# A change to a kernel

A Trainium2 kernel in raw Bass. Each change is traced through the code before it is run; then its result is given, and at the end why.

## The inputs

From the reference program:

~~~python
kernel_name = 'mk_xattn_ffn_d4_seqx_r8_8cd1f0'
~~~

The reference program's inputs, by name, type and shape:

~~~text
x: float32 [16, 128, 256]
ctx_2048: float32 [16, 128, 256]
L0_xattn_encoding: float32 [2, 1, 1, 256, 8]
L0_xattn_Wq: float32 [128, 128]
L0_xattn_bq: float32 [128]
L0_xattn_Wk: float32 [128, 128]
L0_xattn_bk: float32 [128]
L0_xattn_Wv: float32 [128, 128]
L0_xattn_bv: float32 [128]
L0_xattn_Wm: float32 [128, 128]
L0_xattn_bm: float32 [128]
L0_ffn_w_fc: float32 [1024, 256]
L0_ffn_w_proj: float32 [256, 1024]
L1_ffn_gate_w: float32 [32, 256]
L1_ffn_w_gate_up: float32 [32, 256, 352]
L1_ffn_w_down: float32 [32, 176, 256]
L1_ffn_ws_gate_up: float32 [256, 704]
L1_ffn_ws_down: float32 [352, 256]
L2_xattn_Wq: float32 [256, 256]
L2_xattn_Wk: float32 [64, 256]
L2_xattn_Wv: float32 [64, 256]
L2_xattn_Wfc: float32 [256, 256]
L2_xattn_bfc: float32 [256]
L2_ffn_gate_w: float32 [8, 256]
L2_ffn_gate_b: float32 [8]
L2_ffn_W1: float32 [8, 128, 256]
L2_ffn_W2: float32 [8, 256, 128]
L2_ffn_W3: float32 [8, 128, 256]
L2_ffn_Ws1: float32 [128, 256]
L2_ffn_Ws2: float32 [256, 128]
L2_ffn_Ws3: float32 [128, 256]
L3_xattn_ln_w: float32 [256]
L3_xattn_ln_b: float32 [256]
L3_xattn_wq: float32 [2048, 256]
L3_xattn_wq_scale: float32 []
L3_xattn_q_in_scale: float32 [256]
L3_xattn_wqx: float32 [2048, 256]
L3_xattn_wqx_scale: float32 []
L3_xattn_qx_in_scale: float32 [256]
L3_xattn_wk: float32 [1024, 256]
L3_xattn_wk_scale: float32 []
L3_xattn_k_in_scale: float32 [256]
L3_xattn_wv: float32 [1024, 256]
L3_xattn_wv_scale: float32 []
L3_xattn_v_in_scale: float32 [256]
L3_xattn_w_kv_x: float32 [2048, 256]
L3_xattn_qln_w: float32 [128]
L3_xattn_qln_b: float32 [128]
L3_xattn_kln_w: float32 [128]
L3_xattn_kln_b: float32 [128]
L3_xattn_qxln_w: float32 [128]
L3_xattn_qxln_b: float32 [128]
L3_xattn_kxln_w: float32 [128]
L3_xattn_kxln_b: float32 [128]
L3_xattn_wproj: float32 [256, 4096]
L3_xattn_proj_w_scale: float32 []
L3_xattn_proj_in_scale: float32 []
L3_xattn_proj_smooth: float32 [4096]
L3_ffn_wg: float32 [32, 256]
L3_ffn_w1: float32 [32, 256, 96]
L3_ffn_v1: float32 [32, 256, 96]
L3_ffn_w2: float32 [32, 96, 256]
~~~

## The kernel

This version passes the check below. Parts that the changes do not touch are left out, as marked.

~~~python
from contextlib import ExitStack
import numpy as np
import concourse.bass as bass
from concourse import mybir
F32 = mybir.dt.float32
BF16 = mybir.dt.bfloat16
I32 = mybir.dt.int32
F32R = mybir.dt.float32r
ALU = mybir.AluOpType
ACT = mybir.ActivationFunctionType
AX = mybir.AxisListType
RMAX = bass.bass_isa.ReduceOp.absmax
B, S, D = 16, 128, 256
P = 128
T = B * S
# ... lines 16 to 27 left out
                def _(sp):
                    for s in self.sems:
                        sp.sem_clear(s)
        self.ctx.close()
    def sb(self, name, shape, dt=F32):
        return self.ctx.enter_context(self.nc.sbuf_tensor(f"{self.name}_{name}", shape, dt))
    def ps(self, name, shape, dt=F32):
        return self.ctx.enter_context(self.nc.psum_tensor(f"{self.name}_{name}", shape, dt))
    def sem(self, name):
        s = self.ctx.enter_context(self.nc.semaphore(f"{self.name}_{name}"))
        self.sems.append(s)
        return s
def wait(engine, sem, value):
    if isinstance(value, int) and value <= 0:
        return
    engine.wait_ge(sem, value)
def at_batch(b, k, c):
    if isinstance(b, int):
        return k * b + c
    i, q = b
    return i * (2 * k) + (k * q + c)
def index(b):
    if isinstance(b, int):
        return b
    i, q = b
    return i * 2 + q
def parity(b):
    return b % 2 if isinstance(b, int) else b[1] % 2
def cols(tile, b):
    if isinstance(b, int):
        return tile[:, b, :]
    return tile[:, bass.ds(index(b), 1), :].rearrange("p a n -> p (a n)")
def col(tile, b):
    if isinstance(b, int):
        return tile[:, b:b + 1]
    return tile[:, bass.ds(index(b), 1)]
def row_stats(nc, X, mean, rstd, name, n=D, loads=(), loads_in=None, twice=False):
# ... lines 65 to 75 left out
            def _(sp):
                for dst, src in loads:
                    sp.dma_start(dst, src).then_inc(loads_in, 16)
# ... lines 79 to 96 left out
            def _(pool):
                nc.gpsimd.memset(half[:, :], -0.5).then_inc(half_ready, 1)
                pool.wait_ge(half_ready, 1)
                pool.wait_ge(var_ready, 1)
                nc.gpsimd.tensor_tensor(rstd[:, :], var[:, :], half[:, :], ALU.pow)
QUERY_PARTS = [0, 1, 2, 0, 1, 0]
KEY_PARTS = [0, 0, 0, 1, 1, 2]
PARTS = 3
I16 = mybir.dt.int16
class Attention:
    WAVES_HELD = 6
    def __init__(self, nc, st, X, name, heads, width, n, halves, scale, lead, stacks, values):
        self.nc, self.st, self.X, self.name = nc, st, X, name
        self.HEADS, self.HD, self.N, self.C = heads, width, n, n // P
# ... lines 111 to 115 left out
        self.W = heads * self.C * n // 1024
        self.QUADS = self.W // 2
        self.scale = scale
# ... lines 119 to 123 left out
        N, C, G = self.N, self.C, self.G
        sb, sem = st.sb, st.sem
# ... lines 126 to 131 left out
        self.ident = sb("ident", [P, P])
# ... lines 133 to 143 left out
        self.on = sb("on", [P, 2, D])
        self.mean = sb("mean", [P, B])
        self.rstd = sb("rstd", [P, B])
# ... lines 147 to 159 left out
        self.high_ready = sem("high_ready")
# ... lines 161 to 168 left out
        self.turned = sem("turned")
# ... lines 170 to 183 left out
        self.added = sem("added")
# ... lines 185 to 289 left out
        rows = slice(0, 8 * self.TQ)
# ... lines 291 to 363 left out
        rows = 32 * self.G
# ... lines 365 to 385 left out
        rows = (8 if self.HALVES == 2 else PARTS) * self.TQ
# ... lines 387 to 404 left out
        rows = 4 * self.G
# ... lines 406 to 419 left out
def stage_l0_attention(nc, dram, X):
    with Stage(nc, "a0") as st:
        a = Attention(nc, st, X, "a0", heads=16, width=8, n=256, halves=2, scale=1.0 / float(np.sqrt(8.0)), lead=32,
                      stacks=3, values=4)
        W, LEAD, DONE = a.W, a.LEAD, a.DONE
        xn = st.sb("xn", [P, 2, D])
        turn = st.sb("turn", [P, 2, 2, 2, D])
        r = st.sb("r", [P, 2, 2, D])
        parts = st.sb("parts", [P, 2, PARTS, 2, D], BF16)
# ... lines 429 to 440 left out
        summed = st.sem("summed")
# ... lines 442 to 625 left out
def stage_l1_attention(nc, dram, X):
    with Stage(nc, "a1") as st:
        a = Attention(nc, st, X, "a1", heads=8, width=16, n=256, halves=1, scale=0.25, lead=16, stacks=4, values=5)
        W, LEAD, DONE = a.W, a.LEAD, a.DONE
        xn = st.sb("xn", [P, 2, D])
        rest = st.sb("rest", [P, 2, 2, D])
        parts = st.sb("parts", [P, 2, 2, PARTS, 2, D], BF16)
# ... lines 633 to 745 left out
def stage_l2_attention(nc, dram, X):
    with Stage(nc, "a2") as st:
        a = Attention(nc, st, X, "a2", heads=32, width=8, n=128, halves=2, scale=1.0 / float(np.sqrt(8.0)), lead=18,
                      stacks=4, values=5)
        W, LEAD, DONE = a.W, a.LEAD, a.DONE
        xn = st.sb("xn", [P, 2, D])
        xt = st.sb("xt", [P, 2, 2, P])
        r = st.sb("r", [P, 3, D])
        parts = st.sb("parts", [P, 2, PARTS, 3, D], BF16)
# ... lines 755 to 923 left out
def normalised_transposed(nc, dram, X, xnt, ident, gate, name, loads=(), loads_in=None, stats=None):
    with Stage(nc, name) as st:
        mean, rstd = stats or (st.sb("mean", [P, B]), st.sb("rstd", [P, B]))
        xs = st.sb("xs", [P, 2, 4, D])
# ... lines 928 to 930 left out
        turned = st.sem("turned")
# ... lines 932 to 934 left out
            def _(sp):
                sp.dma_start(ident[:, :], dram["ident"]).then_inc(ident_in, 16)
                tile, source, gate_in = gate
                sp.dma_start(tile[:, :, :], source).then_inc(gate_in, 16)
# ... lines 939 to 941 left out
            def _(dve):
                for b in range(B // 4):
                    wait(dve, turned, b - 1)
                    for u in range(4):
                        k = b * 4 + u
                        nc.vector.tensor_scalar(xs[:, b % 2, u, :], X[:, k, :], mean[:, k:k + 1], rstd[:, k:k + 1],
                                                ALU.subtract, ALU.mult).then_inc(rows_ready, 1)
# ... lines 949 to 960 left out
            def _(act):
                for b in range(B // 4):
                    act.wait_ge(turned, b + 1)
                    nc.scalar.copy(xnt[:, :, b * 512:b * 512 + 512], tp[:, b % 2, :, :]).then_inc(taken, 1)
def router_logits(nc, xnt, gate, n_experts, logits, name):
    with Stage(nc, name) as st:
        gw, _, gate_in = gate
# ... lines 968 to 971 left out
            def _(pe):
                pe.wait_ge(gate_in, 16)
                for b in range(B):
                    for c in range(2):
                        last = nc.tensor.matmul(lp[:, b, :], xnt[:, c, b * P:b * P + P], gw[:, c, :],
                                                start=(c == 0), stop=(c == 1))
                last.then_inc(logits_done, 1)
            @block.vector
            def _(dve):
                dve.wait_ge(logits_done, 1)
                nc.vector.tensor_copy(logits[:, :, :], lp[:, :, :])
# ... lines 983 to 999 left out
    src, step, turn = equal, 1, 0
# ... lines 1001 to 1005 left out
        src, step, turn = dst, 2 * step, 1 - turn
# ... lines 1007 to 1032 left out
def share_of_experts(nc, share, n_experts, ident, sharet, name):
    E = n_experts
    with Stage(nc, name) as st:
        first = st.sb("first", [P, B, E], BF16)
        second = st.sb("second", [P, B, E], BF16)
        rest = st.sb("rest", [P, B, E])
        parts = st.sb("parts", [P, B, P])
# ... lines 1040 to 1042 left out
        turned = st.sem("turned")
        with nc.Block() as block:
            @block.gpsimd
            def _(pool):
                nc.gpsimd.memset(parts[:, :, :], 0.0).then_inc(cleared, 1)
# ... lines 1048 to 1064 left out
            def _(pe):
                pe.wait_ge(parts_ready, 1)
                for b in range(B):
                    last = nc.tensor.transpose(tp[:, b * P:b * P + P], parts[:, b, :], ident[:, :])
                last.then_inc(turned, 1)
# ... lines 1070 to 1078 left out
        self.owner = st.sb("owner", [P, tiles, P], BF16) if owner else None
        self.x_high = st.sb("x_high", [P, 2, 2, 512], F32R)
        self.x_low = st.sb("x_low", [P, 2, 2, 512], F32R)
        self.w_in = st.sem("w_in")
# ... lines 1083 to 1091 left out
            silu = st.sb("silu", [P, 2, 512])
            gated = st.sb("gated", [P, 2, 512])
# ... lines 1094 to 1097 left out
            y_ps = st.ps("y_ps", [P, 4, 512])
# ... lines 1099 to 1107 left out
            silu_ready = st.sem("silu_ready")
            gated_ready = st.sem("gated_ready")
            hidden_ready = st.sem("hidden_ready")
            down_done = st.sem("down_done")
            added = st.sem("added")
# ... lines 1113 to 1116 left out
                def _(sp):
                    for t in range(R, L):
                        sp.wait_ge(w_low_ready, t - R + 1)
                        sp.dma_start(self.raw[:, t % R, :, :, :], self.w13[:, t, :, :, :]).then_inc(raw_in[t % R], 16)
# ... lines 1121 to 1164 left out
                    def down(tb, t):
                        pe.wait_ge(hidden_ready, tb * L + t + 1)
                        if t == 0:
                            wait(pe, added, tb)
                        for k in range(4):
                            last = nc.tensor.matmul(y_ps[:, k, 0:D], hidden[:, t % 2, k * P:k * P + P],
                                                    self.w2[:, t, :], start=(t == 0), stop=(t == L - 1))
                        last.then_inc(down_done, 1)
# ... lines 1173 to 1182 left out
                def _(act):
                    nc.scalar.copy(self.x_high[:, 0, :, :], xnt[:, :, rows(0)]).then_inc(x_high_ready, 1)
                    for tb in range(4):
                        for t in range(L):
                            act.wait_ge(gate_done, tb * L + t + 1)
                            wait(act, gated_ready, tb * L + max(t - 1, 0))
                            nc.scalar.activation(silu[:, t % 2, :], g_ps[:, :], ACT.Silu).then_inc(silu_ready, 1)
# ... lines 1190 to 1216 left out
def stage_l2_experts(nc, dram, X):
    E = 8
# ... lines 1219 to 1222 left out
        ident = st.sb("ident", [P, P])
# ... lines 1224 to 1237 left out
                def _(sp):
                    sp.dma_start(gb[:, :], dram["f2_gate_b"]).then_inc(gb_in, 16)
                @block.scalar
                def _(act):
                    on_act(act)
# ... lines 1243 to 1254 left out
def stage_l3_experts(nc, dram, X):
    E, K, F = 32, 8, 96
    with Stage(nc, "f3") as st:
# ... lines 1258 to 1260 left out
        ident = st.sb("ident", [P, P])
# ... lines 1262 to 1273 left out
                def _(act):
                    on_act(act)
# ... lines 1276 to 1300 left out
def stage_l0_ffn(nc, dram, X):
    HID = 4 * D
    OC = HID // P
    with Stage(nc, "f0") as st:
        mean, rstd = st.sb("mean", [P, B]), st.sb("rstd", [P, B])
# ... lines 1306 to 1312 left out
        scale = st.sb("scale", [P, 4])
        unscale = st.sb("unscale", [P, 4])
        out_scale = st.sb("out_scale", [P, 2])
        ident = st.sb("ident", [P, P])
        w_in = st.sem("w_in")
        row_stats(nc, X, mean, rstd, "f0s", loads=[(wfc[:, :], dram["f0_wfc"]), (wproj[:, :], dram["f0_wproj"]),
                                                   (ident[:, :], dram["ident"])], loads_in=w_in)
        with Stage(nc, "f0q") as qt:
# ... lines 1321 to 1331 left out
            turned = qt.sem("turned")
# ... lines 1333 to 1335 left out
                def _(pool):
                    pool.wait_ge(peak_ready, 1)
                    nc.gpsimd.partition_all_reduce(peak_all[:, 0:3], peak[:, 0:3], P, RMAX).then_inc(peak_known, 1)
# ... lines 1339 to 1388 left out
        with Stage(nc, "f0h") as ht:
# ... lines 1390 to 1394 left out
            with Stage(nc, "f0u") as ut:
# ... lines 1396 to 1398 left out
                with nc.Block() as block:
# ... lines 1400 to 1416 left out
                    def _(act):
                        with act.Fori(0, OC // 2) as i:
                            for u in range(2):
                                act.wait_ge(h_done, i * 2 + (u + 1))
                                nc.scalar.activation(hid[:, bass.ds(i * 2 + u, 1), :].rearrange("p a n -> p (a n)"),
                                                     h_ps[:, u, :], ACT.Relu, scale=out_scale[:, 0:1]).then_inc(h_taken, 1)
                    @block.vector
                    def _(dve):
                        with dve.Fori(0, OC) as i:
                            dve.wait_ge(h_taken, i + 1)
                            nc.vector.tensor_reduce(peaks[:, bass.ds(i, 1)], hid[:, bass.ds(i, 1), :], AX.XY, ALU.max)
            PAIRS = B // 2
            with Stage(nc, "f0d") as dt:
                y_ps = dt.ps("y_ps", [P, 2, 2, 512])
# ... lines 1431 to 1436 left out
                y_done = dt.sem("y_done")
                y_added = dt.sem("y_added")
                with nc.Block() as block:
                    @block.gpsimd
                    def _(pool):
                        pool.wait_ge(peak_ready, 1)
                        nc.gpsimd.partition_all_reduce(peak_all[:, 3:4], peak[:, 3:4], P, RMAX).then_inc(peak_known, 1)
                    @block.vector
                    def _(dve):
# ... lines 1446 to 1454 left out
                        def quantise(b):
# ... lines 1456 to 1463 left out
                            wait(dve, y_done, at_batch(b, 1, -1))
                            nc.vector.tensor_tensor(hid8[:, parity(b), :, :], h, m, ALU.subtract).then_inc(hid_ready, 1)
                            nc.vector.drain()
                        def add(b):
                            dve.wait_ge(y_done, at_batch(b, 1, 1))
# ... lines 1469 to 1483 left out
                    def _(act):
                        act.wait_ge(unscale_ready, 1)
                        def square(b):
# ... lines 1487 to 1490 left out
                            nc.scalar.activation(scaled[:, parity(b), :, :], h, ACT.Identity,
                                                 scale=unscale[:, 3:4]).then_inc(squared, 1)
# ... lines 1493 to 1495 left out
                    def _(pe):
                        def product(b):
# ... lines 1498 to 1504 left out
                            last.then_inc(y_done, 1)
# ... lines 1506 to 1510 left out
def lay_out_experts(v, a):
# ... lines 1512 to 1537 left out
    a["f3_w"] = packed(flat_units(v["L3_ffn_w1"]), flat_units(v["L3_ffn_v1"]), v["L3_ffn_w2"].reshape(-1, D))
    a["f3_owner"] = owners(32, 96)
    a["f1_gate"] = chunked(v["L1_ffn_gate_w"].T)
    gu = v["L1_ffn_w_gate_up"].reshape(32, 2, P, 352).transpose(2, 0, 1, 3).reshape(P, 32, 704)
    down = np.zeros((P, 32, 2, D), np.float32)
    down[:88] = v["L1_ffn_w_down"].reshape(32, 2, 88, D).transpose(2, 0, 1, 3)
    a["f1_w"] = np.concatenate([gu, down.reshape(P, 32, 512)], 2)
# ... lines 1545 to 1547 left out
    a["f1_before"] = (token[:, None] < token[None, :]).astype(np.float32)
    a["f1_ones"] = np.ones((P, P), np.float32)
    a["f1_places"] = np.broadcast_to(np.arange(1, CAPACITY + 1, dtype=np.float32), (P, CAPACITY))
    place = np.full((P, 1), -1.0, np.float32)
    owner = np.zeros((P, 16, P), np.float32)
    for u in range(2):
        place[64 * u:64 * u + CAPACITY, 0] = np.arange(1, CAPACITY + 1)
# ... lines 1555 to 1566 stand in the diff
        mean, rstd = st.sb("mean", [P, B]), st.sb("rstd", [P, B])
        place1 = st.sb("place1", [P, B, E])
# ... lines 1569 to 1576 stand in the diff
        with Stage(nc, "f1r") as rt:
            logits = rt.sb("logits", [P, B, E])
            probs = rt.sb("probs", [P, B, E])
            chosen = rt.sb("chosen", [P, B, E])
            group_top = rt.sb("group_top", [P, B, G])
            keep = rt.sb("keep", [P, B, G])
            before = rt.sb("before", [P, P])
# ... lines 1584 to 1586 left out
            earlier = rt.ps("earlier", [P, B, E])
            sums = rt.ps("sums", [P, B, E])
            turned = rt.ps("turned", [E, T])
# ... lines 1590 to 1595 left out
            router_logits(nc, xnt, gate, E, logits, "f1g")
            with nc.Block() as block:
                on_act, on_dve = softmax_rows(nc, block, logits, probs, E, rt, "sm")
                @block.sync
# ... lines 1600 to 1605 stand in the diff
                @block.scalar
                def _(act):
                    on_act(act)
                @block.vector
                def _(dve):
# ... lines 1611 to 1615 left out
                    v.tensor_tensor(grouped, grouped, keep[:, :, :].unsqueeze(3).broadcast_to([P, B, G, E // G]),
# ... lines 1617 to 1625 left out
                    src, step, turn = totals[0], 1, 1
                    while step < B:
# ... lines 1628 to 1631 left out
                        src, step, turn = dst, 2 * step, 1 - turn
# ... lines 1633 to 1637 left out
                    v.scalar_tensor_tensor(place1[:, :, :], place1[:, :, :], 1.0, valid[:, :, :], ALU.add, ALU.mult)
                    v.scalar_tensor_tensor(weight[:, :, :], probs[:, :, :], SCALE, valid[:, :, :],
# ... lines 1640 to 1643 left out
                    v.tensor_copy(placet[0:E, :], turned[:, :])
                @block.tensor
                def _(pe):
# ... lines 1647 to 1650 left out
                                     start=True, stop=True)
                    nc.tensor.matmul(sums[:, :, :].rearrange("p b e -> p (b e)"), ones[:, :], flat,
                                     start=True, stop=True).then_inc(counted, 1)
                    pe.wait_ge(places_ready, 1)
# ... lines 1655 to 1831 stand in the diff
                with nc.Block() as block:
                    @block.sync
                    def _(sp):
                        sp.dma_start(owner[:, :, :].bitcast(I16), dram["f1_owner"]).then_inc(const_in, 16)
                        sp.dma_start(place[:, :], dram["f1_place"]).then_inc(const_in, 16)
# ... lines 1837 to 1884 stand in the diff
    v = nc.vector
    v.tensor_scalar(v16, v16, -FP8_MAX, FP8_MAX, ALU.max, ALU.min)
    v.drain()
    v.tensor_scalar(exponent.bitcast(I16), v16.bitcast(I16), EXPONENT_BITS >> 16, None, ALU.bitwise_and)
    v.drain()
    return v.tensor_scalar(magic, exponent, 2.0 ** -6, 1.5 * 2.0 ** 4, ALU.max, ALU.mult)
class Layer3Matrices:
    TILES = 8
    def __init__(self, nc, st):
# ... lines 1894 to 1901 left out
        self.high_ready = st.sem("high_ready")
        self.low_ready = st.sem("low_ready")
    def tile(self, t):
# ... lines 1905 to 1908 left out
        scale = None if variant is None else self.in_scale[:, variant, c:c + 1]
        return name, c, n, w[:, 0, c, n:n + 1024], w[:, 1, c, n:n + 1024], scale
    def sp_load(self, sp, dram, t):
        name, c, n, high, low, scale = self.tile(t)
        wait(sp, self.low_ready, t - 1)
        sp.dma_start(self.wraw[:, t % 2, :], dram[name][:, c, n:n + 1024]).then_inc(self.wraw_in[t % 2], 16)
    def act_high(self, act, t):
        name, c, n, high, low, scale = self.tile(t)
        act.wait_ge(self.wraw_in[t % 2], 16 * (t // 2 + 1))
        if scale is None:
            self.nc.scalar.copy(high, self.wraw[:, t % 2, :]).then_inc(self.high_ready, 1)
        else:
            self.nc.scalar.activation(high, self.wraw[:, t % 2, :], ACT.Identity, scale=scale).then_inc(self.high_ready, 1)
    def dve_low(self, dve, t):
        name, c, n, high, low, scale = self.tile(t)
        dve.wait_ge(self.high_ready, t + 1)
        if scale is None:
            self.nc.vector.tensor_tensor(low, self.wraw[:, t % 2, :], high.bitcast(F32),
                                         ALU.subtract).then_inc(self.low_ready, 1)
        else:
            self.nc.vector.scalar_tensor_tensor(low, self.wraw[:, t % 2, :], scale, high.bitcast(F32),
                                                ALU.mult, ALU.subtract).then_inc(self.low_ready, 1)
    def ready(self, engine, own, n):
        engine.wait_ge(self.low_ready, n if own else self.TILES + n)
class Layer3Pass:
# ... lines 1934 to 1980 left out
        self.nc, self.dram, self.X, self.mats, self.mean, self.rstd, self.own = nc, dram, X, matrices, mean, rstd, own
        self.name = name
    def run(self):
        nc, dram = self.nc, self.dram
# ... lines 1985 to 1988 left out
        with Stage(nc, self.name) as st:
            sb, ps, sem = st.sb, st.ps, st.sem
# ... lines 1991 to 1995 left out
            ident = sb("ident", [P, P])
            minus_half = sb("minus_half", [P, 24])
            if own:
# ... lines 1999 to 2001 left out
                xs = sb("xs", [P, D])
# ... lines 2003 to 2029 left out
            t_ps = ps("t_ps", [P, 2, 4, P])
# ... lines 2031 to 2043 left out
            xs_ready = sem("xs_ready")
# ... lines 2045 to 2066 left out
            added = sem("added")
# ... lines 2068 to 2076 left out
            def steps(engine, tasks, cut_weights=None, cut_output=None):
                def step(a, c, p, r):
                    batch = {"a": a, "c": c, "p": p, "r": r}
# ... lines 2080 to 2098 left out
            with nc.Block() as block:
# ... lines 2100 to 2165 left out
                def _(pe):
# ... lines 2167 to 2172 left out
                    def product(out, b, k, w, columns):
# ... lines 2174 to 2180 left out
                        for i, (lhs, rhs) in enumerate(pairs):
                            mm = nc.tensor.matmul(out, lhs, rhs, start=(i == 0), stop=(i == len(pairs) - 1))
# ... lines 2183 to 2432 left out
        mean, rstd = st.sb("mean", [P, B]), st.sb("rstd", [P, B])
# ... lines 2434 to 2436 left out
            def _(sp):
                sp.dma_start(mats.in_scale[:, :, :], dram["a3_in_scale"]).then_inc(mats.scale_in, 16)
                for t in range(2):
                    mats.sp_load(sp, dram, t)
# ... lines 2441 to 2461 left out
    one = np.ones((P, 8), np.float32)
# ... lines 2463 to 2480 left out
    ident = np.eye(P, dtype=f)
# ... lines 2482 to 2495 left out
    for k, rows in (("q", token), ("k", np.arange(P))):
# ... lines 2497 to 2521 left out
def network(nc, dram, out, stages=STAGES):
    with ExitStack() as ctx:
        X = ctx.enter_context(nc.sbuf_tensor("X", [P, B, D], F32))
# ... lines 2525 to 2528 left out
            def _(sp):
                sp.dma_start(X[:, :, :], dram["x"]).then_inc(x_in, 16)
                sp.wait_ge(x_in, 16)
# ... lines 2532 to 2535 left out
            def _(sp):
                for j in range(4):
                    for k in range(2):
                        first = 16 * (4 * k + j)
                        sp.dma_start(out.rearrange("b p n -> p b n")[first:first + 16],
                                     X[2 * j + k:P:8, :, :]).then_inc(x_out, 16)
                sp.wait_ge(x_out, 8 * 16)
def build(nc, arrays, stages=STAGES):
    dram = {k: nc.dram_tensor(f"in_{k}", a.shape, I16 if a.dtype == np.int16 else F32, kind="ExternalInput").ap() for k, a in arrays.items()}
# ... lines 2545 to 2554 left out
~~~

## The check

Each version is built for the chip and then run in the instruction-level simulator with its race detector on. The run must end, and the outputs must be finite and agree with the reference within bounds. A version can fail by a data race, a semaphore race, a deadlock, NaN or inf, wrong values, a read of memory that it has not written, or a refusal by the build. The simulator fills memory that was never written with NaN and refuses most reads of bytes that still belong to an earlier tile. The race detector takes semaphore waits and drains, with what follows from them, as order. Queue order serves between TensorE's matmuls and transposes, except in the row-tile case below; on another engine it does not order a compute instruction's write after an earlier compute instruction's read, whatever the distance. It also counts as data races, when nothing orders them, two engines on one PSUM bank and 32-partition quadrant, reads included; two matmuls from different row tiles of one tiling mode into one bank and quadrant; and two Pool instructions in which different Q7 cores both read or both write the same 16 partitions, the cores being counted from each operand's start partition. A wait on an engine's compute instruction covers its earlier compute instructions. Most reads of SBUF or PSUM bytes last written under another tensor's name are refused, padding included.

## Change 1, to the kernel above

~~~diff
--- before.py
+++ after.py
@@ -1555,12 +1555,17 @@
         for q in range(16):
             owner[2 * q + u:PARTS * 32:32, q, 64 * u:64 * u + CAPACITY] = 1.0
     a["f1_place"], a["f1_owner"] = place, bf16_bits(owner)
+    same = np.zeros((4, 4, 8, 8, CAPACITY), np.float32)
+    same[:, 0] = np.eye(8, dtype=np.float32)[None, :, :, None]
+    group = np.repeat(np.eye(4, dtype=np.float32), 32, axis=0)
+    a["f1_same"] = np.concatenate([same.reshape(P, 8 * CAPACITY), group], 1)
 CAPACITY = 48
 def stage_l1_experts(nc, dram, X):
     E, G, KG, K, C = 32, 8, 3, 6, CAPACITY
     SCALE = 16.0
     F = 88
     Q = E // 2
+    SLOTS = 6
     W = 704 + 2 * D
     with Stage(nc, "f1") as st:
         xnt = st.sb("xnt", [P, 2, T])
@@ -1569,8 +1574,10 @@
         weight = st.sb("weight", [P, B, E])
         ident = st.sb("ident", [P, P])
         placet = st.sb("placet", [P, T], BF16)
-        weightt = st.sb("weightt", [P, T], BF16)
         experts = GatedExperts(nc, st, dram, "f1_shared", 3, None)
+        w = st.sb("w", [P, SLOTS, 2, W])
+        w_in = [st.sem(f"w_in{k}") for k in range(SLOTS)]
+        source = dram["f1_w"].rearrange("p (q u) n -> p q u n", u=2)
         gate = (st.sb("gw", [P, 2, E]), dram["f1_gate"], st.sem("gate_in"))
         normalised_transposed(nc, dram, X, xnt, ident, gate, "f1n", loads=experts.loads, loads_in=experts.w_in,
                               stats=(mean, rstd))
@@ -1600,6 +1607,8 @@
                 def _(sp):
                     for dst, src in ((before, "f1_before"), (ones, "f1_ones")):
                         sp.dma_start(dst[:, :], dram[src]).then_inc(const_in, 16)
+                    for q in range(SLOTS):
+                        sp.dma_start(w[:, q, :, :], source[:, q, :, :]).then_inc(w_in[q], 16)
                 @block.gpsimd
                 def _(pool):
                     nc.gpsimd.memset(placet[:, :], 0.0).then_inc(cleared, 1)
@@ -1655,177 +1664,199 @@
                     for b in range(B):
                         last = nc.tensor.transpose(turned[:, b * P:b * P + P], place1[:, b, :], ident[:, :])
                     last.then_inc(turned_done, 1)
-        share_of_experts(nc, weight, E, ident, weightt, "f1t")
         with Stage(nc, "f1x") as xt:
-            xbt = xt.sb("xbt", [P, 2, E * C])
-            results = xt.sb("results", [P, Q, D])
+            xbt = xt.sb("xbt", [P, 2, E * C + 64 - C])
+            slot_weight = xt.sb("slot_weight", [P, Q])
             with Stage(nc, "f1d") as dt:
-                xs = dt.sb("xs", [P, D])
-                rest = dt.sb("rest", [P, D])
-                parts = dt.sb("parts", [P, 2, PARTS, D], BF16)
-                hot = dt.sb("hot", [P, 2, E, C], BF16)
+                xs = dt.sb("xs", [P, 2, D])
+                parts = dt.sb("parts", [P, 2, 2, D], F32R)
+                hot = dt.sb("hot", [P, 2, E, C], F32R)
                 places = dt.sb("places", [P, C])
+                same = dt.sb("same", [P, 8 * C + 4])
+                spread = dt.sb("spread", [P, 8 * C])
+                wp = dt.sb("wp", [P, B, 4, 32])
                 x_ps = dt.ps("x_ps", [P, 2, E * C])
+                ws_ps = dt.ps("ws_ps", [P, 512])
+                slot_ps = dt.ps("slot_ps", [P, 512])
                 places_in = dt.sem("places_in")
+                zeroed = dt.sem("zeroed")
+                weight_ready = dt.sem("weight_ready")
+                xs_ready = dt.sem("xs_ready")
+                high_ready = dt.sem("high_ready")
                 hot_ready = dt.sem("hot_ready")
                 sent = dt.sem("sent")
+                spread_ready = dt.sem("spread_ready")
+                slots_done = dt.sem("slots_done")
+                by_group = weight[:, :, :].rearrange("p b (j e) -> p (b j) e", j=4)
+                wflat = wp[:, :, :, :].rearrange("p b j n -> p (b j) n")
                 with nc.Block() as block:
                     @block.sync
                     def _(sp):
                         sp.dma_start(places[:, :], dram["f1_places"]).then_inc(places_in, 16)
+                        sp.dma_start(same[:, :], dram["f1_same"]).then_inc(places_in, 16)
+                    @block.gpsimd
+                    def _(pool):
+                        nc.gpsimd.memset(wflat, 0.0).then_inc(zeroed, 1)
+                        nc.gpsimd.memset(xbt[:, :, E * C:], 0.0).then_inc(zeroed, 1)
+                        nc.gpsimd.memset(slot_weight[:, :], 0.0).then_inc(zeroed, 1)
                     @block.vector
                     def _(dve):
-                        def batch(b):
-                            q = parity(b)
-                            wait(dve, sent, at_batch(b, 1, -1))
-                            nc.vector.tensor_scalar(xs[:, :], cols(X, b), col(mean, b), col(rstd, b),
-                                                    ALU.subtract, ALU.mult)
-                            nc.vector.drain()
-                            nc.vector.tensor_copy(parts[:, q, 0, :], xs[:, :])
-                            nc.vector.drain()
-                            nc.vector.tensor_tensor(rest[:, :], xs[:, :], parts[:, q, 0, :], ALU.subtract)
-                            nc.vector.drain()
-                            nc.vector.tensor_copy(parts[:, q, 1, :], rest[:, :])
-                            nc.vector.drain()
-                            nc.vector.tensor_tensor(parts[:, q, 2, :], rest[:, :], parts[:, q, 1, :], ALU.subtract)
-                            p1 = place1[:, b, :] if isinstance(b, int) else \
-                                place1[:, bass.ds(index(b), 1), :].rearrange("p a n -> p (a n)")
-                            nc.vector.tensor_tensor(hot[:, q, :, :], p1.unsqueeze(2).broadcast_to([P, E, C]),
-                                                    places[:, :].unsqueeze(1).broadcast_to([P, E, C]),
-                                                    ALU.is_equal).then_inc(hot_ready, 1)
-                        dve.wait_ge(places_in, 16)
-                        batch(0)
-                        batch(1)
-                        with dve.Fori(1, B // 2) as i:
-                            batch((i, 0))
-                            batch((i, 1))
+                        dve.wait_ge(places_in, 32)
+                        for b in range(B):
+                            wait(dve, high_ready, b - 1)
+                            nc.vector.tensor_scalar(xs[:, b % 2, :], X[:, b, :], mean[:, b:b + 1], rstd[:, b:b + 1],
+                                                    ALU.subtract, ALU.mult).then_inc(xs_ready, 1)
+                            wait(dve, sent, b - 1)
+                            nc.vector.tensor_tensor(hot[:, b % 2, :, :],
+                                                    place1[:, b, :].unsqueeze(2).broadcast_to([P, E, C]),
+                                                    places[:, :].unsqueeze(1).broadcast_to([P, E, C]), ALU.is_equal)
+                            dve.wait_ge(high_ready, b + 1)
+                            nc.vector.tensor_tensor(parts[:, b % 2, 1, :], xs[:, b % 2, :],
+                                                    parts[:, b % 2, 0, :].bitcast(F32), ALU.subtract
+                                                    ).then_inc(hot_ready, 1)
                         dve.wait_ge(sent, B)
-                        nc.vector.tensor_copy(xbt[:, 0, :], x_ps[:, 0, :])
+                        nc.vector.tensor_tensor(spread[:, :], ws_ps[:, 0:8 * C], same[:, 0:8 * C],
+                                                ALU.mult).then_inc(spread_ready, 1)
+                        nc.vector.tensor_copy(xbt[:, 0, 0:E * C], x_ps[:, 0, :])
+                        dve.wait_ge(slots_done, 1)
+                        dve.wait_ge(zeroed, 3)
+                        for u in range(2):
+                            rows = slice(64 * u, 64 * u + C)
+                            nc.vector.tensor_copy(slot_weight[rows, :], slot_ps[rows, 0:Q])
                     @block.tensor
                     def _(pe):
-                        def batch(b, first=False, last=False):
-                            q = parity(b)
-                            pe.wait_ge(hot_ready, at_batch(b, 1, 1))
-                            hotf = hot[:, q, :, :].rearrange("p e c -> p (e c)")
+                        for b in range(B):
+                            pe.wait_ge(hot_ready, b + 1)
+                            hotf = hot[:, b % 2, :, :].rearrange("p e c -> p (e c)")
                             for c in range(2):
                                 for k in range(E * C // 512):
-                                    for p in range(PARTS):
-                                        mm = nc.tensor.matmul(x_ps[:, c, k * 512:k * 512 + 512],
-                                                              parts[:, q, p, c * P:c * P + P],
-                                                              hotf[:, k * 512:k * 512 + 512],
-                                                              start=(first and p == 0), stop=(last and p == PARTS - 1))
+                                    for p in range(2):
+                                        nc.tensor.matmul(x_ps[:, c, k * 512:k * 512 + 512],
+                                                         parts[:, b % 2, p, c * P:c * P + P],
+                                                         hotf[:, k * 512:k * 512 + 512],
+                                                         start=(b == 0 and p == 0), stop=(b == B - 1 and p == 1))
+                            if b == 0:
+                                pe.wait_ge(weight_ready, 1)
+                            for j in range(4):
+                                mm = nc.tensor.matmul(ws_ps[32 * j:32 * j + 32, 0:8 * C], wp[:, b, j, :],
+                                                      hotf[:, 8 * C * j:8 * C * j + 8 * C].bitcast(F32),
+                                                      start=(b == 0), stop=(b == B - 1))
                             mm.then_inc(sent, 1)
-                        batch(0, first=True)
-                        batch(1)
-                        with pe.Fori(1, B // 2 - 1) as i:
-                            batch((i, 0))
-                            batch((i, 1))
-                        batch(B - 2)
-                        batch(B - 1, last=True)
+                        pe.wait_ge(spread_ready, 1)
+                        for e in range(E):
+                            q, u, j, k = e // 2, e % 2, e // 8, e % 8
+                            mm = nc.tensor.matmul(slot_ps[64 * u:64 * u + C, q:q + 1], spread[:, k * C:k * C + C],
+                                                  same[:, 8 * C + j:8 * C + j + 1], start=True, stop=True)
+                        mm.then_inc(slots_done, 1)
                     @block.scalar
                     def _(act):
+                        for b in range(B):
+                            if b == 1:
+                                act.wait_ge(zeroed, 1)
+                                nc.scalar.copy(wflat[:, :, 0:8], by_group).then_inc(weight_ready, 1)
+                            act.wait_ge(xs_ready, b + 1)
+                            wait(act, sent, b - 1)
+                            nc.scalar.copy(parts[:, b % 2, 0, :], xs[:, b % 2, :]).then_inc(high_ready, 1)
                         act.wait_ge(sent, B)
-                        nc.scalar.copy(xbt[:, 1, :], x_ps[:, 1, :])
-            SLOTS = 4
+                        nc.scalar.copy(xbt[:, 1, 0:E * C], x_ps[:, 1, :])
+            results = xt.sb("results", [P, Q, 2, D], F32R)
             with Stage(nc, "f1w") as wt:
-                w = wt.sb("w", [P, SLOTS, 2, W])
-                silu = wt.sb("silu", [P, 2, 2, 2, C])
-                gated = wt.sb("gated", [P, 2, 2, 2, 64])
+                silu = wt.sb("silu", [P, 2, 2 * F])
+                gated = wt.sb("gated", [P, 2, 2 * F])
+                gatedt = wt.sb("gatedt", [P, 2, 2, P])
                 gu_ps = wt.ps("gu_ps", [P, 2, 512])
+                t_ps = wt.ps("t_ps", [P, 2, 512])
                 y_ps = wt.ps("y_ps", [P, 2, 512])
-                w_in = [wt.sem(f"w_in{s}") for s in range(SLOTS)]
-                gated_zero = wt.sem("gated_zero")
                 gu_done = wt.sem("gu_done")
                 silu_ready = wt.sem("silu_ready")
                 gated_ready = wt.sem("gated_ready")
+                turned = wt.sem("turned")
+                gatedt_ready = wt.sem("gatedt_ready")
                 y_done = wt.sem("y_done")
+                high_taken = wt.sem("high_taken")
                 y_taken = wt.sem("y_taken")
-                def gu_view(s):
-                    return gu_ps[0:F, s, 0:8 * C].rearrange("p (u m h c) -> p u m h c", u=2, m=2, h=2)
+                def t_view(q):
+                    return t_ps[0:F, q % 2, 0:2 * P].rearrange("p (h n) -> p h n", h=2)
                 with nc.Block() as block:
                     @block.sync
                     def _(sp):
-                        source = dram["f1_w"].rearrange("p (q u) n -> p q u n", u=2)
-                        for s in range(SLOTS):
-                            sp.dma_start(w[:, s, :, :], source[:, s, :, :]).then_inc(w_in[s], 16)
-                        with sp.Fori(1, Q // SLOTS) as i:
-                            for s in range(SLOTS):
-                                sp.wait_ge(y_done, i * SLOTS + (s + 1 - SLOTS))
-                                sp.dma_start(w[:, s, :, :], source[:, bass.ds(i * SLOTS + s, 1), :, :].rearrange(
-                                    "p a u n -> p (a u) n")).then_inc(w_in[s], 16)
-                    @block.gpsimd
-                    def _(pool):
-                        nc.gpsimd.memset(gated[:, :, :, :, :], 0.0).then_inc(gated_zero, 1)
-                    def twos(engine, body):
-                        with engine.Fori(0, Q // SLOTS) as i:
-                            for first in range(0, SLOTS, 2):
-                                body(i, first)
+                        for q in range(SLOTS, Q):
+                            sp.wait_ge(y_done, q - SLOTS + 1)
+                            sp.dma_start(w[:, q % SLOTS, :, :], source[:, q, :, :]).then_inc(w_in[q % SLOTS], 16)
                     @block.tensor
                     def _(pe):
-                        def body(i, first):
-                            for s in range(2):
-                                k = first + s
-                                pe.wait_ge(w_in[k], i * 16 + 16)
-                                pe.wait_ge(gated_ready, i * SLOTS + first)
+                        def gate_up(q):
+                            pe.wait_ge(w_in[q % SLOTS], 16 * (q // SLOTS + 1))
+                            wait(pe, gated_ready, q - 1)
+                            for c in range(2):
                                 for u in range(2):
-                                    rows = (i * SLOTS + k) * 2 + u
-                                    for m in range(4):
-                                        for c in range(2):
-                                            mm = nc.tensor.matmul(
-                                                gu_ps[0:F, s, (u * 4 + m) * C:(u * 4 + m + 1) * C],
-                                                w[:, k, u, c * 352 + m * F:c * 352 + (m + 1) * F],
-                                                xbt[:, c, bass.ds(rows * C, C)], start=(c == 0), stop=(c == 1))
-                                mm.then_inc(gu_done, 1)
-                            for s in range(2):
-                                k = first + s
-                                pe.wait_ge(gated_ready, i * SLOTS + (k + 1))
-                                pe.wait_ge(y_taken, i * SLOTS + first)
+                                    first = (2 * q + u) * C
+                                    mm = nc.tensor.matmul(gu_ps[64 * u:64 * u + 64, q % 2, 0:4 * F],
+                                                          xbt[:, c, first:first + 64],
+                                                          w[:, q % SLOTS, u, c * 4 * F:c * 4 * F + 4 * F],
+                                                          start=(c == 0), stop=(c == 1))
+                            mm.then_inc(gu_done, 1)
+                        def turn(q):
+                            pe.wait_ge(gated_ready, q + 1)
+                            wait(pe, gatedt_ready, q - 1)
+                            for h in range(2):
+                                mm = nc.tensor.transpose(t_view(q)[:, h, :], gated[:, q % 2, h * F:h * F + F], ident[:, :])
+                            mm.then_inc(turned, 1)
+                        def down(q):
+                            pe.wait_ge(gatedt_ready, q + 1)
+                            wait(pe, y_taken, q - 1)
+                            for h in range(2):
                                 for u in range(2):
-                                    for h in range(2):
-                                        mm = nc.tensor.matmul(y_ps[64 * u:64 * u + 64, s, 0:D], gated[0:F, s, u, h, :],
-                                                              w[0:F, k, u, 704 + h * D:704 + (h + 1) * D],
-                                                              start=(h == 0), stop=(h == 1))
-                                mm.then_inc(y_done, 1)
-                        twos(pe, body)
+                                    mm = nc.tensor.matmul(y_ps[64 * u:64 * u + 64, q % 2, 0:D],
+                                                          gatedt[0:F, q % 2, h, 64 * u:64 * u + 64],
+                                                          w[0:F, q % SLOTS, u, 704 + h * D:704 + h * D + D],
+                                                          start=(h == 0), stop=(h == 1))
+                            mm.then_inc(y_done, 1)
+                        for q in range(Q + 2):
+                            if q < Q:
+                                gate_up(q)
+                            if 0 < q <= Q:
+                                turn(q - 1)
+                            if q > 1:
+                                down(q - 2)
                     @block.scalar
                     def _(act):
-                        def body(i, first):
-                            for s in range(2):
-                                act.wait_ge(gu_done, i * SLOTS + (first + s + 1))
-                                act.wait_ge(gated_ready, i * SLOTS + first)
-                                for u in range(2):
-                                    mm = nc.scalar.activation(silu[0:F, s, u, :, :], gu_view(s)[:, u, 0, :, :], ACT.Silu)
-                                mm.then_inc(silu_ready, 1)
-                        twos(act, body)
+                        for q in range(Q + 2):
+                            if q < Q:
+                                act.wait_ge(gu_done, q + 1)
+                                wait(act, gated_ready, q - 1)
+                                nc.scalar.activation(silu[:, q % 2, :], gu_ps[:, q % 2, 0:2 * F],
+                                                     ACT.Silu).then_inc(silu_ready, 1)
+                            if 0 < q <= Q:
+                                act.wait_ge(turned, q)
+                                wait(act, y_done, q - 2)
+                                nc.scalar.copy(gatedt[0:F, (q - 1) % 2, :, :], t_view(q - 1)).then_inc(gatedt_ready, 1)
+                            if q > 1:
+                                act.wait_ge(y_done, q - 1)
+                                nc.scalar.activation(results[:, q - 2, 0, :], y_ps[:, q % 2, 0:D], ACT.Identity,
+                                                     scale=slot_weight[:, q - 2:q - 1]).then_inc(high_taken, 1)
                     @block.vector
                     def _(dve):
-                        def body(i, first):
-                            for s in range(2):
-                                dve.wait_ge(silu_ready, i * SLOTS + (first + s + 1))
-                                dve.wait_ge(y_done, i * SLOTS + first)
-                                for u in range(2):
-                                    mm = nc.vector.tensor_tensor(gated[0:F, s, u, :, 0:C], silu[0:F, s, u, :, :],
-                                                                 gu_view(s)[:, u, 1, :, :], ALU.mult)
-                                mm.then_inc(gated_ready, 1)
-                            for s in range(2):
-                                k = first + s
-                                dve.wait_ge(y_done, i * SLOTS + (k + 1))
-                                nc.vector.tensor_copy(
-                                    results[:, bass.ds(i * SLOTS + k, 1), :].rearrange("p a n -> p (a n)"),
-                                    y_ps[:, s, 0:D]).then_inc(y_taken, 1)
-                        dve.wait_ge(gated_zero, 1)
-                        twos(dve, body)
+                        for q in range(Q + 2):
+                            if q < Q:
+                                dve.wait_ge(silu_ready, q + 1)
+                                wait(dve, turned, q - 1)
+                                nc.vector.tensor_tensor(gated[:, q % 2, :], silu[:, q % 2, :],
+                                                        gu_ps[:, q % 2, 2 * F:4 * F], ALU.mult).then_inc(gated_ready, 1)
+                            if q > 1:
+                                dve.wait_ge(high_taken, q - 1)
+                                nc.vector.scalar_tensor_tensor(results[:, q - 2, 1, :], y_ps[:, q % 2, 0:D],
+                                                               slot_weight[:, q - 2:q - 1],
+                                                               results[:, q - 2, 0, :].bitcast(F32),
+                                                               ALU.mult, ALU.subtract).then_inc(y_taken, 1)
             with Stage(nc, "f1c") as ct:
                 owner = ct.sb("owner", [P, Q, P], BF16)
                 place = ct.sb("place", [P, 1])
-                wrep = ct.sb("wrep", [P, 2, 512])
-                back = ct.sb("back", [P, 2, 512])
+                back = ct.sb("back", [P, 2, 512], F32R)
                 pos_ps = ct.ps("pos_ps", [P, 2, 512])
-                w_ps = ct.ps("w_ps", [P, 2, 512])
                 out_ps = ct.ps("out_ps", [P, 4, 512])
                 const_in = ct.sem("const_in")
                 spread_done = ct.sem("spread_done")
-                wrep_ready = ct.sem("wrep_ready")
                 back_ready = ct.sem("back_ready")
                 summed = ct.sem("summed")
                 added = ct.sem("added")
@@ -1837,48 +1868,42 @@
                     @block.tensor
                     def _(pe):
                         pe.wait_ge(const_in, 32)
-                        with pe.Fori(0, 4) as tb:
-                            def spread(q):
-                                pe.wait_ge(back_ready, tb * Q + max(q - 1, 0))
-                                nc.tensor.matmul(pos_ps[:, q % 2, :], owner[:, q, :], placet[:, bass.ds(tb * 512, 512)],
-                                                 start=True, stop=True)
-                                nc.tensor.matmul(w_ps[:, q % 2, :], owner[:, q, :], weightt[:, bass.ds(tb * 512, 512)],
-                                                 start=True, stop=True).then_inc(spread_done, 1)
-                            def collect(q):
-                                pe.wait_ge(back_ready, tb * Q + (q + 1))
+                        def spread(n):
+                            tb, q = divmod(n, Q)
+                            wait(pe, back_ready, n - 1)
+                            nc.tensor.matmul(pos_ps[:, q % 2, :], owner[:, q, :], placet[:, tb * 512:tb * 512 + 512],
+                                             start=True, stop=True).then_inc(spread_done, 1)
+                        def collect(n):
+                            tb, q = divmod(n, Q)
+                            pe.wait_ge(back_ready, n + 1)
+                            for t in range(4):
                                 if q == 0:
-                                    pe.wait_ge(added, tb)
-                                for t in range(4):
-                                    mm = nc.tensor.matmul(out_ps[:, t, 0:D], back[:, q % 2, t * P:t * P + P],
-                                                          results[:, q, :], start=(q == 0), stop=(q == Q - 1))
-                                mm.then_inc(summed, 1)
-                            spread(0)
-                            for q in range(Q):
-                                if q + 1 < Q:
-                                    spread(q + 1)
-                                collect(q)
-                    @block.scalar
-                    def _(act):
-                        with act.Fori(0, 4) as tb:
-                            for q in range(Q):
-                                act.wait_ge(spread_done, tb * Q + (q + 1))
-                                act.wait_ge(back_ready, tb * Q + max(q - 1, 0))
-                                nc.scalar.copy(wrep[:, q % 2, :], w_ps[:, q % 2, :]).then_inc(wrep_ready, 1)
+                                    wait(pe, added, 4 * (tb - 1) + t + 1)
+                                mm = nc.tensor.matmul(out_ps[:, t, :], back[:, q % 2, t * P:t * P + P],
+                                                      results[:, q, :, :].rearrange("p k n -> p (k n)"),
+                                                      start=(q == 0), stop=(q == Q - 1))
+                            mm.then_inc(summed, 1)
+                        spread(0)
+                        for n in range(4 * Q):
+                            if n + 1 < 4 * Q:
+                                spread(n + 1)
+                            collect(n)
                     @block.vector
                     def _(dve):
                         dve.wait_ge(const_in, 32)
-                        with dve.Fori(0, 4) as tb:
-                            for q in range(Q):
-                                dve.wait_ge(wrep_ready, tb * Q + (q + 1))
-                                dve.wait_ge(summed, tb * Q + max(q - 1, 0))
-                                nc.vector.scalar_tensor_tensor(back[:, q % 2, :], pos_ps[:, q % 2, :], place[:, 0:1],
-                                                               wrep[:, q % 2, :], ALU.is_equal,
-                                                               ALU.mult).then_inc(back_ready, 1)
-                            dve.wait_ge(summed, tb * Q + Q)
-                            for t in range(4):
-                                x = X[:, bass.ds(tb * 4 + t, 1), :].rearrange("p a n -> p (a n)")
-                                mm = nc.vector.tensor_tensor(x, x, out_ps[:, t, 0:D], ALU.add)
-                            mm.then_inc(added, 1)
+                        for n in range(4 * Q):
+                            tb, q = divmod(n, Q)
+                            dve.wait_ge(spread_done, n + 1)
+                            wait(dve, summed, n - 1)
+                            nc.vector.tensor_scalar(back[:, q % 2, :], pos_ps[:, q % 2, :], place[:, 0:1], None,
+                                                    ALU.is_equal).then_inc(back_ready, 1)
+                            if q == Q - 1:
+                                dve.wait_ge(summed, n + 1)
+                                for t in range(4):
+                                    x = X[:, tb * 4 + t, :]
+                                    nc.vector.tensor_tensor(x, x, out_ps[:, t, 0:D], ALU.add)
+                                    nc.vector.drain()
+                                    nc.vector.tensor_tensor(x, x, out_ps[:, t, D:2 * D], ALU.add).then_inc(added, 1)
         experts.run(X, xnt, None, "f1e")
 HEAD = 128
 def round_fp8_magic16(nc, v16, exponent, magic):
~~~

### Trace

1. The hunks in order.
- Host: new `f1_same`, [128, 388], an eye(8) pattern on rows 32j..32j+7 plus four group columns.
- `SLOTS = 6` moves to stage level.
- `weightt` goes; `w` [P,6,2,1216] and `w_in[0..5]` move into stage f1.
- The f1r SyncE queue loads six weight slots.
- `share_of_experts` goes. f1d uses two F32R parts and adds `same`, `spread`, `wp`, `ws_ps`, `slot_ps` and six semaphores; f1x adds `slot_weight`, and `xbt` grows by 16 columns.
- f1w puts tokens on partitions and adds `t_ps`, `gatedt`, `turned`, `gatedt_ready`, `high_taken`; `results` becomes high and low F32R.
- f1c drops `wrep`, `w_ps` and the ScalarE block; `added` counts 4 per token block.

2. PSUM. f1d: `x_ps` is 2×1536 fp32, 6 banks, plus `ws_ps` and `slot_ps`: 8. f1w: 2+2+2 = 6. f1c: 2+4 = 6. All fit.

3. SBUF per partition during f1d, in bytes: X 16384, xnt 16384, place1 and weight 4096, ident 512, placet 4096, w 58368, xbt 12416, xs 2048, parts 4096, hot 12288, wp 8192, same 1552, spread 1536: about 142,000. In f1w the f1d tiles give way to `results` 32768 and about 5,000 more. `w` also lives through `experts.run`. The buffers of `GatedExperts` are mostly left out, so no total can be formed.

4. f1d, can the loop start? VectorE b=0 writes `xs` (xs_ready 1) and `hot`, then needs `high_ready` 1. ScalarE b=0 copies the high part (1). VectorE raises `hot_ready` 1. TensorE b=0 needs `weight_ready` 1, raised by ScalarE at b=1 after `zeroed` 1, ahead of its `xs_ready` wait. No cycle. At b=2 ScalarE needs `sent` 1, which follows. At b=15 the waits are `sent` 14 and `high_ready` 16, both reachable.

5. Slot reuse in f1d. `xs[b%2]` is read at b-2 by ScalarE (`wait(dve, high_ready, b - 1)` covers it) and by VectorE's own subtraction. Is that same-engine write after read ordered? At b=2 the write of `xs[:,0]` follows the subtraction of b=0, which raised `hot_ready` 1. The write of b=2 is preceded by `high_ready` ≥ 1 and, from trip 1, `high_ready` ≥ 2; `wait(dve, sent, b - 1)` of trip 1 has value 0 and is skipped. `high_ready` 2 is ScalarE's b=1 copy, which waits on `zeroed` 1 and `xs_ready` 2, with `sent` 0 skipped. `xs_ready` 2 is raised by VectorE's b=1 `tensor_scalar`, issued after the b=0 subtraction, and a wait on an engine's compute instruction covers its earlier compute instructions. The chain closes it. In general `high_ready` b follows `xs_ready` b, from trip b-1, which comes after the subtraction of b-2.

6. `hot` and `parts` of slot b%2 were read by TensorE at b-2; both writers wait `sent` b-1. ScalarE's overwrite of the high part against VectorE's read at b-2 follows from `xs_ready` b+1.

7. `zeroed`: three GpSimd memsets. ScalarE waits for 1, the `wflat` memset; VectorE waits for 3. The memsets write different tensors over all 128 partitions from partition 0, so each core keeps its own 16 partitions. All increments come from one engine. The `xbt` padding is read only in f1w, after the block ends. `places_in` 32 needs both DMAs in full.

8. The tail of f1d. After `sent` 16, VectorE reads `ws_ps` (bank 7 of the stage), then `x_ps[:, 0]` (three banks), while ScalarE reads `x_ps[:, 1]` (the other three); 1536 fp32 is exactly three banks, so none is shared. TensorE writes `slot_ps` after `spread_ready`, VectorE reads it after `slots_done`. The four `ws_ps` groups sit in four different quadrants, which the Trainium skill, "PSUM — Partial Sum Buffer", calls independent. The `slot_ps` matmuls each start and stop, and `first_mm` clears bits, not data, so columns 0..15 of rows 0..47 and 64..111, exactly those read, survive.

9. Slot weight value: `ws_ps[32j+m, k*C+c]` sums weight[token, 8j+m]·hot[token, 8j+k, c]; `same` keeps m=k; group column j sums rows of group j. For e=19: q=9, u=1, j=2, k=3, the weight of slot c of expert 19. Correct. Rows 48..63 and 112..127 hold zero.

10. `gate_up`: the last window, q=15, u=1, is columns 1488..1552, the width of `xbt`. Rows 48..63 carry the next expert's tokens, finite, later scaled by zero. The groups u=0 and u=1 interleave in one bank but on quadrants 0-1 and 2-3, all on one row tile. Gate columns 0:176 and up columns 176:352 match the old view m=0,1 against 2,3. `gu_ps` reuse: `gated_ready` q-1 covers VectorE's read at q-2, and ScalarE's through `silu_ready`. The two readers are ordered by `silu_ready`.

11. Counts in f1w. TensorE trip q: gate_up(q), turn(q-1) needing `gated_ready` q, down(q-2) needing `gatedt_ready` q-1 and `y_taken` q-3. ScalarE trip q needs `turned` q, `y_done` q-2, then q-1, all raised in TensorE trip q or before. VectorE trip q raises `gated_ready` q+1 before waiting on `high_taken` q-1. No cycle for q = 0, 2, 17. `gatedt[(q-1)%2]` was last read by down(q-3), which raises `y_done` q-2: covered. `t_ps` reuse rests on `gatedt_ready` q-1, `gated` reuse on `turned` q-1. `y_ps[q%2]` equals slot (q-2)%2; its readers are ordered by `high_taken`, its rewrite by `y_taken`.

12. Weights. q=6 waits `y_done` 1 and refills slot 0; gate_up(6) waits `w_in[0]` 32. Slot 3 at q=15 needs 48 from loads 3, 9, 15. Each semaphore has one DMA in flight. The first six loads are issued in f1r and awaited only in f1w, while stages open and close. `w` and `w_in` belong to stage f1, so their bytes and counts are not reused or cleared meanwhile. The block-end lines are left out.

13. f1c. spread(n) rewrites `pos_ps` after `back_ready` n-1; `back` is rewritten after `summed` n-1. At n=16, spread(16) precedes collect(15) and needs `back_ready` 15; VectorE at n=15 raises 16, waits `summed` 16, adds; collect(16) needs 17 and `added` 1..4, one per bank t. Each `out_ps[:, t, :]` is one full bank of 512, so TensorE on bank 0 never meets VectorE on bank 1. The drain orders the two additions into x. Unmatched rows have place -1 and `results` rows there are written zeros.

14. Operands. F32R tiles written by ScalarE and VectorE feed matmuls with both operands F32R; `wp` meets `hot` bitcast to F32. `scalar_tensor_tensor` takes one PSUM tensor input. The copy into `slot_weight` starts at partitions 0 and 64. The Trainium skill does not say whether the F32R forms here, an `is_equal` output or an in-place reading as F32, are accepted. One-hot values are exact, and high plus low restores the fp32 value.

15. No certain fault was found. The riskiest new access is TensorE's read of `wp` against the memset and ScalarE's copy, closed by `act.wait_ge(zeroed, 1)` and `pe.wait_ge(weight_ready, 1)`; next is the `xs` reuse of step 5. Open risks are SBUF space with `w` held through `experts.run`, the F32R operand forms, and the partial wait on `zeroed`. The forecast is a pass.

Verdict before the run: it passes the check (chance of passing: 66 in 100).

### Result

The version passed the check. It also gave the right result on a Trainium2 chip.

## Why change 1 passed

A near version failed with a data race:

~~~text
RaceCondition: Serialization hazard (Pool instruction with Q7 core 0 writing SBUF partitions 32-47 then Pool instruction with Q7 core 2 writing SBUF partitions 32-47): the earlier instruction is Pool instruction #265 and engine Pool is only synchronized with Pool instructions through #263 when the current instruction issues; two Q7 cores both reading, or both writing, the same 16 SBUF partitions at the same time can corrupt data and hang the Pool engine (seen on trn2 hardware). Make the Pool engine wait for the earlier instruction's completion before it issues the current one.
Earlier instruction:
[cut]
~~~

From that version to this one (the hunks that bear on the fault; one other is left out):

~~~diff
--- before.py
+++ after.py
@@ -1558,5 +1558,6 @@
     same = np.zeros((4, 4, 8, 8, CAPACITY), np.float32)
     same[:, 0] = np.eye(8, dtype=np.float32)[None, :, :, None]
-    a["f1_same"] = same.reshape(P, 8 * CAPACITY)
+    group = np.repeat(np.eye(4, dtype=np.float32), 32, axis=0)
+    a["f1_same"] = np.concatenate([same.reshape(P, 8 * CAPACITY), group], 1)
 CAPACITY = 48
 def stage_l1_experts(nc, dram, X):
@@ -1672,7 +1673,6 @@
                 hot = dt.sb("hot", [P, 2, E, C], F32R)
                 places = dt.sb("places", [P, C])
-                same = dt.sb("same", [P, 8 * C])
+                same = dt.sb("same", [P, 8 * C + 4])
                 spread = dt.sb("spread", [P, 8 * C])
-                group = dt.sb("group", [P, 4])
                 wp = dt.sb("wp", [P, B, 4, 32])
                 x_ps = dt.ps("x_ps", [P, 2, E * C])
@@ -1698,8 +1698,4 @@
                     def _(pool):
                         nc.gpsimd.memset(wflat, 0.0).then_inc(zeroed, 1)
-                        nc.gpsimd.memset(group[:, :], 0.0).then_inc(zeroed, 1)
-                        pool.wait_ge(zeroed, 2)
-                        for j in range(4):
-                            nc.gpsimd.memset(group[32 * j:32 * j + 32, j:j + 1], 1.0).then_inc(zeroed, 1)
                         nc.gpsimd.memset(xbt[:, :, E * C:], 0.0).then_inc(zeroed, 1)
                         nc.gpsimd.memset(slot_weight[:, :], 0.0).then_inc(zeroed, 1)
@@ -1748,9 +1744,8 @@
                             mm.then_inc(sent, 1)
                         pe.wait_ge(spread_ready, 1)
-                        pe.wait_ge(zeroed, 6)
                         for e in range(E):
                             q, u, j, k = e // 2, e % 2, e // 8, e % 8
                             mm = nc.tensor.matmul(slot_ps[64 * u:64 * u + C, q:q + 1], spread[:, k * C:k * C + C],
-                                                  group[:, j:j + 1], start=True, stop=True)
+                                                  same[:, 8 * C + j:8 * C + j + 1], start=True, stop=True)
                         mm.then_inc(slots_done, 1)
                     @block.scalar
~~~

The weakest place is the GpSimd queue of stage `f1d`, where three memsets follow one another with no wait between them. The deciding rule comes from the message and the check: two different Q7 cores may not write the same 16 partitions in unordered Pool instructions, the cores being counted from the operand's start partition. Here `wflat`, `xbt[:, :, E * C:]` and `slot_weight[:, :]` all start at partition 0 and span 128 partitions, so partitions 32-47 belong to core 2 each time.

The near version built `group` on GpSimd with `memset(group[32 * j:32 * j + 32, j:j + 1], 1.0)`. For j = 1 the operand starts at partition 32, so core 0 writes partitions 32-47. The only wait, `pool.wait_ge(zeroed, 2)`, covered the first two memsets. That fits the message: synchronized through #263, likely the zeroing of `group`, which makes #265 likely j = 1. The later instruction, core 2 on partitions 32-47, is likely the full-height `xbt` memset. The hazard is real on trn2.

The passing version appends the four group columns to `f1_same` on the host and reads `same[:, 8 * C + j:8 * C + j + 1]`. That read is ordered by `dve.wait_ge(places_in, 32)` and then `pe.wait_ge(spread_ready, 1)`.

The trace in hindsight. Step 7 decided it: the three memsets start at partition 0 over all 128 partitions, so no two cores share 16 partitions. Step 15 named `wp` and the `xs` reuse as riskiest; of this queue it listed only the partial wait on `zeroed`, not the hazard between Q7 cores.

Steps 7 and 12 rested on left-out lines for the order at block ends and the semaphore clears. The bank number of `ws_ps` in step 8 was a guess. Step 3 formed no total.

The build and the check settle the SBUF space and the partial wait on `zeroed`; the right result on the chip supports the F32R operand forms for these inputs.

To carry over. When a change adds GpSimd instructions back to back, compare the start partitions of their operands: two writes that start at different partitions and cover some of the same partitions can put two Q7 cores on the same 16 partitions, and then a wait that covers the earlier one, or an explicit drain, must stand between them.
